# A change to a kernel

A Trainium2 kernel in raw Bass. Each change is traced through the code before it is run; then its result is given, and at the end why.

## The inputs

From the reference program:

~~~python
kernel_name = 'mk_prb_d1_jaxref_r8_9ae71d'
_drawn_inputs = setup_inputs
def setup_inputs(seed: int=0):
    np.random.seed(seed)
    _w = jnp.asarray
    def _L0_attn_setup():
        import jax, jax.numpy as jnp
        import numpy as np
        IN_DIM = 128
        OUT_DIM = 128
        key = jax.random.key(seed)
        ks = jax.random.split(key, 7)
        B, S = (4, 256)
        x = jax.random.normal(ks[0], (B, S, IN_DIM), dtype=jnp.float32)
        s = 1.0 / np.sqrt(IN_DIM)
        Wk = jax.random.uniform(ks[1], (OUT_DIM, IN_DIM), minval=-s, maxval=s, dtype=jnp.float32)
        Wq = jax.random.uniform(ks[2], (OUT_DIM, IN_DIM), minval=-s, maxval=s, dtype=jnp.float32)
        Wv = jax.random.uniform(ks[3], (OUT_DIM, IN_DIM), minval=-s, maxval=s, dtype=jnp.float32)
        bk = jax.random.uniform(ks[4], (OUT_DIM,), minval=-s, maxval=s, dtype=jnp.float32)
        bq = jax.random.uniform(ks[5], (OUT_DIM,), minval=-s, maxval=s, dtype=jnp.float32)
        bv = jax.random.uniform(ks[6], (OUT_DIM,), minval=-s, maxval=s, dtype=jnp.float32)
        return {'x': x, 'Wk': Wk, 'bk': bk, 'Wq': Wq, 'bq': bq, 'Wv': Wv, 'bv': bv}
    _L0_attn_in = _L0_attn_setup()
    def _L0_ffn_setup():
        import jax, jax.numpy as jnp
        import numpy as np
        D_MODEL = 128
        D_HIDDEN = 512
        NUM_BANKS = 16
        NUM_SELECTED = 2
        key = jax.random.key(seed)
        ks = jax.random.split(key, 7)
        s = 0.02
        return {'tensor': jax.random.normal(ks[0], (4, 128, D_MODEL), dtype=jnp.float32), 'Wr': jax.random.normal(ks[1], (D_MODEL, NUM_BANKS), dtype=jnp.float32) * s, 'br': jnp.zeros((NUM_BANKS,), dtype=jnp.float32), 'W1': jax.random.normal(ks[2], (NUM_BANKS, D_MODEL, D_HIDDEN), dtype=jnp.float32) * s, 'b1': jnp.zeros((NUM_BANKS, D_HIDDEN), dtype=jnp.float32), 'W2': jax.random.normal(ks[3], (NUM_BANKS, D_HIDDEN, D_MODEL), dtype=jnp.float32) * s, 'b2': jnp.zeros((NUM_BANKS, D_MODEL), dtype=jnp.float32)}
    _L0_ffn_in = _L0_ffn_setup()
    _d = {'L0_attn_x': _L0_attn_in['x'], 'L0_attn_Wk': _L0_attn_in['Wk'], 'L0_attn_bk': _L0_attn_in['bk'], 'L0_attn_Wq': _L0_attn_in['Wq'], 'L0_attn_bq': _L0_attn_in['bq'], 'L0_attn_Wv': _L0_attn_in['Wv'], 'L0_attn_bv': _L0_attn_in['bv'], 'L0_ffn_Wr': _L0_ffn_in['Wr'], 'L0_ffn_br': _L0_ffn_in['br'], 'L0_ffn_W1': _L0_ffn_in['W1'], 'L0_ffn_b1': _L0_ffn_in['b1'], 'L0_ffn_W2': _L0_ffn_in['W2'], 'L0_ffn_b2': _L0_ffn_in['b2']}
    _x0 = _d['L0_attn_x']
    _d['L0_attn_x'] = jax.random.normal(jax.random.fold_in(jax.random.key(seed), 1), (2, 1024, 128), dtype=_x0.dtype)
    del _x0
    return _d
def setup_inputs(seed=0):
    import zlib
    import numpy as np
    out = dict(_drawn_inputs(seed))
    spreads = {'L0_ffn_br': (0.0, 0.617), 'L0_ffn_b1': (0.0, 0.8), 'L0_ffn_b2': (0.0, 0.621)}
    factors = {'L0_attn_bk': 64.0,
     'L0_attn_bq': 30.672,
     'L0_ffn_Wr': 3.811,
     'L0_ffn_W1': 7.095,
     'L0_ffn_W2': 5.466,
     'L0_attn_Wq': 3.09}
    for name, (base, spread) in spreads.items():
        noise = np.random.default_rng([zlib.crc32(name.encode()), seed]).standard_normal(out[name].shape)
        drawn = base * np.exp(spread * noise) if base else spread * noise
        out[name] = jnp.asarray(drawn.astype(out[name].dtype))
    for name, factor in factors.items():
        out[name] = (out[name] * factor).astype(out[name].dtype)
    return out
~~~

## The kernel

This version passes the check below. Parts that the changes do not touch are left out, as marked.

~~~python
import itertools
from contextlib import ExitStack
import concourse.bass as bass
from concourse import mybir
ALU = mybir.AluOpType
ACT = mybir.ActivationFunctionType
AX = mybir.AxisListType
F32 = mybir.dt.float32
F16 = mybir.dt.float16
BF16 = mybir.dt.bfloat16
I32 = mybir.dt.int32
U32 = mybir.dt.uint32
P = 128
HUGE = 3.0e38
def attention_and_top2_experts(nc, x, Wk, bk, Wq, bq, Wv, bv, Wr, br, W1, b1, W2, b2, out):
    B, S, D = x.shape
    E = Wr.shape[1]
    HID = W1.shape[2]
    K = 2
    NT = B * S // P
    TB = S // P
    NCH = HID // P
    TILES = K * NT + E - 1
    EPS = 1e-5
    SCALE = float(D) ** -0.5
    G = 4
    NG = NT // G
    TOP = 8
    assert D == P and HID == NCH * P and E <= 16
    ROW = D + 2
    TILE_COLS = TILES + 1
    LOST = 1 << 20
    WG = 4
    NW = E // WG
# ... lines 35 to 41 stand in the diff
    assert WORDS * IN_WORD == TILE_COLS
    NYL = 8
    TYL = NT // NYL
# ... lines 45 to 51 stand in the diff
    DVE_TILES = [(2, 3), (), (2, 3), (2, 3)]
    GATES = 13
# ... lines 54 to 59 stand in the diff
    with ExitStack() as ctx:
        def sb(name, shape, dt):
            return ctx.enter_context(nc.sbuf_tensor(name, shape, dt))
        def sem(name):
            return ctx.enter_context(nc.semaphore(name))
        xin = sb("xin", [P, NT, D], F32)
        rows = sb("rows", [P, NT, ROW], F32)
        xT = sb("xT", [P, NT * P], F32)
        qT = sb("qT", [P, NT * P], F32)
        kT = sb("kT", [P, NT * P], F32)
        v = sb("v", [P, NT, D], F32)
# ... lines 71 to 116 left out
        spread = sb("spread", [P, 2, TILE_COLS], F32)
        erow = sb("erow", [P, 2 * TILE_COLS + E + NYB], I32)
        sent_of = sb("sent_of", [P, 2, NYB], F32)
        sixteens = sb("sixteens", [P, IN_WORD], F32)
        weighted = sb("weighted", [P, WORDS, IN_WORD], F32)
        words = sb("words", [P, WORDS], I32)
        second = sb("second", [P, TILE_COLS], I32)
        pair = sb("pair", [P, TILE_COLS], I32)
        sumsq = sb("sumsq", [P, E], F32)
        floored = sb("floored", [P, E], F32)
# ... lines 127 to 136 left out
        rinv = sb("rinv", [P, NT], F32)
        tick = sb("tick", [P, 2, 480], F32)
        loaded = sb("loaded", [P, 1], F32)
        slots = sb("slots", [P, TILES, ROW], F32)
        slots_i = slots[:, :, :].rearrange("p t c -> p (t c)").bitcast(I32).rearrange("p (t c) -> p t c", t=TILES)
        flat_slots = slots[:, :, :].rearrange("p t c -> p (t c)")
        assert NT * K * D <= (E - 1) * HID
# ... lines 144 to 147 left out
        def early(n):
            a = taken[0]
            taken[0] += n
            assert taken[0] <= TILES * ROW
# ... lines 152 to 156 left out
        before = early_f16(P)
# ... lines 158 to 160 left out
        wvr = early(VR)
        pick = early(NT * TOP).bitcast(U32).rearrange("p (t n) -> p t n", n=TOP)
        pos = early(NT * E).rearrange("p (t e) -> p t e", e=E)
        keep = early_f16(E * G).rearrange("p (e t) -> p e t", e=E)
        chosen = early_f16(E * NT).rearrange("p (g e t) -> p g e t", g=NG, e=E)
        sofar = early_f16(E * NT).rearrange("p (g e t) -> p g e t", g=NG, e=E)
        hid_w, xslot_w = NHB * HID, NXS * D
        assert hid_w + xslot_w <= NT * P
        hid = xT[:, 0:hid_w].rearrange("p (s h) -> p s h", s=NHB)
        xslot = xT[:, hid_w:hid_w + xslot_w].bitcast(F16).rearrange("p (s a d) -> p s a d", s=NXS, a=2)
        diag = [a[:, :].rearrange("p (t s) -> p t s", s=P) for a in (qT, kT)]
        w1lo = w1[:, :, :].rearrange("p e h -> p (e h)").bitcast(F16).rearrange("p (e h) -> p e h", e=2 * E)
        pS = [ctx.enter_context(nc.psum_tensor(f"pS{n}", [P, 1024], F32)) for n in range(2)]
# ... lines 174 to 179 stand in the diff
            both = pS[1] if g == 1 else pOO
            return both[:, :].rearrange("p (a c) -> p a c", a=2)[:, :, 0:2 * VR].rearrange("p a (b c) -> p a b c", b=2)
        def pQ(n):
            return pA(n % 2) if n < NG else pA(1 if n == NG + 1 else 3)
        x_in = [sem(f"x_in{g}") for g in range(NG)]
        wv_in = sem("wv_in")
        wr_in = sem("wr_in")
        wqk_in = sem("wqk_in")
        brb_in = sem("brb_in")
        bqk_in = sem("bqk_in")
        b1_in = sem("b1_in")
        b2_in = sem("b2_in")
        bv_in = sem("bv_in")
        w1_in = [sem(f"w1_in{n}") for n in range(NW)]
        w2_in = [sem(f"w2_in{n}") for n in range(NW)]
        blank_sent = sem("blank_sent")
        rows_sent = sem("rows_sent")
        slots_in = [sem(f"slots_in{n}") for n in range(len(XG) - 1)]
        y_sent = [sem(f"y_sent{n}") for n in range(NYB)]
        pairs_in = [sem(f"pairs_in{n}") for n in range(NYL)]
        out_sent = sem("out_sent")
        ident_made = sem("ident_made")
# ... lines 202 to 207 stand in the diff
        wT_copied = sem("wT_copied")
        var_done = sem("var_done")
        std_done = sem("std_done")
        nbias_done = sem("nbias_done")
        xn_act = sem("xn_act")
        xn_pool = sem("xn_pool")
        xT_done = sem("xT_done")
        xT_copied = sem("xT_copied")
        xn_dve = sem("xn_dve")
        values_done = sem("values_done")
        lg_read = sem("lg_read")
        total_read = sem("total_read")
        sofar_done = sem("sofar_done")
        ranks_done = sem("ranks_done")
        slotrow_done = sem("slotrow_done")
        spread_done = sem("spread_done")
        erow_made = sem("erow_made")
        erow_done = sem("erow_done")
# ... lines 226 to 231 left out
        v_copied = sem("v_copied")
# ... lines 233 to 235 left out
        scale_done = sem("scale_done")
# ... lines 237 to 246 left out
        o_done = sem("o_done")
        o_read = sem("o_read")
        pair_done = sem("pair_done")
# ... lines 250 to 268 left out
        def sums_of(c):
            return pA(TILES + c)[:, 0:TYL * D]
        def words_on(engine):
            _, got = nc.values_load_multi_w_load_instructions(
                words[0:1, :], engines=[engine], min_val=0, max_val=16 ** IN_WORD - 1,
                skip_runtime_bounds_check_because="sums of numbers below 16")
            return got
        def expert_of(got, j):
            return got[j // IN_WORD] // 16 ** (j % IN_WORD) % 16
        def groups_until(t):
            return sum(-(-(u % TB + 1) // G) for u in range(t))
        def chunk_of(j):
            return [n for n, a in enumerate(XG) if a <= j][-1]
# ... lines 282 to 289 left out
        def _(sp):
            def load_x(g):
                sp.dma_start(xin[:, G * g:G * g + G, :], x_v[:, G * g:G * g + G, :]).then_inc(x_in[g], 16)
# ... lines 293 to 295 left out
            sp.dma_start(wvr[:, D:VR], Wr).then_inc(wr_in, 16)
# ... lines 297 to 303 left out
            for n in range(NW):
                here = slice(WG * n, WG * n + WG)
                sp.dma_start(w1[:, here, :], w1_v[:, here, :]).then_inc(w1_in[n], 16)
            for n in range(NW):
                here = slice(WG * n, WG * n + WG)
                sp.dma_start(w2[:, here, :], w2_v[:, here, :]).then_inc(w2_in[n], 16)
# ... lines 310 to 313 left out
            def rows_from(a, z):
                for b in range(a, z, IDS):
                    _, got = nc.values_load_multi_w_load_instructions(
                        erow[0:1, b:min(b + IDS, z)], engines=[mybir.EngineType.SP], min_val=0, max_val=E * REGION - P,
                        skip_runtime_bounds_check_because="the rows of the experts' regions")
                    yield from got
            sp.wait_ge(erow_done, 1)
            sp.wait_ge(blank_made, 1)
            for row in rows_from(2 * TILE_COLS, 2 * TILE_COLS + E):
                sp.dma_start(slots_dram[bass.ds(row, P), :], blank.bitcast(I32)).then_inc(blank_sent, 16)
            first_rows = list(rows_from(TILE_COLS, TILE_COLS + IDS))
            sp.wait_ge(proj_done, 2 * NG)
            sp.wait_ge(values_done, NG)
            sp.wait_ge(slotrow_done, NG)
            sp.wait_ge(blank_sent, 16 * E)
            sp.wait_ge(rows_sent, 16 * K * NT)
            for j, row in enumerate(itertools.chain(first_rows, rows_from(TILE_COLS + IDS, TILE_COLS + TILES))):
                sp.dma_start(slots_i[:, j, :], slots_dram[bass.ds(row, P), :]).then_inc(slots_in[chunk_of(j)], 16)
            sp.wait_ge(sent_done, 1)
            _, sent = nc.values_load_multi_w_load_instructions(
                erow[0:1, 2 * TILE_COLS + E:2 * TILE_COLS + E + NYB], engines=[mybir.EngineType.SP], min_val=16,
                max_val=16 * (TILES // NYB + 1))
# ... lines 336 to 339 left out
            for n, c in enumerate(DONE):
                here = slice(TYL * c, TYL * c + TYL)
                sp.wait_ge(res_done, n + 1)
                sp.dma_start(out_v[:, here, :], xin[:, here, :]).then_inc(out_sent, 16)
            for n in range(NYB):
                sp.wait_ge(y_sent[n], 16 * len(range(n, TILES, NYB)))
            sp.wait_ge(out_sent, 16 * NYL)
        @block.gpsimd
        def _(pool):
            made = [0]
            def step(ins):
                made[0] += 1
                ins.then_inc(pool_step, 1)
                pool.wait_ge(pool_step, made[0])
# ... lines 354 to 378 left out
            pool.tensor_copy(tileno[:, :], tileno_i[:, :]).then_inc(consts, 1)
            step(pool.memset(causal[:, :], 0.0))
            pool.affine_select(out=causal[:, S - P:], in_=causal[:, S - P:], compare_op=ALU.is_ge, fill=-HUGE,
                               base=0, pattern=[[-1, P]], channel_multiplier=1).then_inc(consts, 1)
            def normalise(g):
                pool.wait_ge(nbias_done, g + 1)
                for t in (G * g + i for i in POOL_TILES[g]):
                    ins = pool.tensor_scalar(rows[:, t, 0:D], xin[:, t, :], rstd[:, t:t + 1], nbias[:, t:t + 1],
                                             ALU.mult, ALU.add)
                ins.then_inc(xn_pool, 1)
# ... lines 389 to 394 stand in the diff
                pool.wait_ge(slotrow_done, g + 1)
# ... lines 396 to 405 stand in the diff
                                        oob_is_err=False).then_inc(y_sent[j % NYB], 16)
# ... lines 407 to 412 stand in the diff
            act.wait_ge(ident_made, 1)
            def std_of(g):
                act.wait_ge(var_done, g + 1)
                nc.scalar.activation(std[:, G * g:G * g + G], mv[:, G * g:G * g + G, 1], ACT.Sqrt,
                                     bias=epsc[:, :]).then_inc(std_done, 1)
            def normalise(g):
                act.wait_ge(nbias_done, g + 1)
                for t in (G * g + i for i in ACT_TILES[g]):
                    ins = nc.scalar.activation(rows[:, t, 0:D], xin[:, t, :], ACT.Identity, bias=nbias[:, t:t + 1],
                                               scale=rstd[:, t:t + 1])
# ... lines 423 to 426 left out
            def v_copy(g):
                act.wait_ge(lg_read, g + 1)
                nc.scalar.copy(v[:, G * g:G * g + G, :].rearrange("p (a b) d -> p a b d", b=2),
                               values_of(g)[:, :, :, 0:D]).then_inc(v_copied, 1)
# ... lines 431 to 468 left out
            def high(e):
                act.wait_ge(scale_done, 1)
                nc.scalar.activation(w1hi[:, e, :], w1[:, e, :], ACT.Copy,
                                     scale=wscale[:, e:e + 1]).then_inc(whi_done, 1)
            def softmax(t):
                n = (t % TB + 1) * P
# ... lines 475 to 479 left out
            def probsT_copy(t):
                u = groups_until(t)
                n = min(t % TB + 1, G) * P
                act.wait_ge(pt_done, u + 1)
                if t >= 2:
                    act.wait_ge(o_done, t - 1)
# ... lines 486 to 506 left out
            for j in range(TILES):
# ... lines 508 to 514 left out
                for c in range(NCH):
                    here = slice(c * P, (c + 1) * P)
                    ins = nc.scalar.activation(hid[:, j % NHB, here], pA(j)[:, here], ACT.Relu, bias=bias_of[c])
# ... lines 518 to 529 left out
        def _(dve):
            made = [0]
            def step(ins):
                made[0] += 1
                ins.then_inc(dve_step, 1)
                dve.wait_ge(dve_step, made[0])
            def moments(g):
                dve.wait_ge(x_in[g], 16)
                for t in range(G * g, G * g + G):
                    ins = dve.bn_stats(stats[:, t, :], xin[:, t, :])
# ... lines 540 to 543 left out
            def inverse_std(g):
                here = slice(G * g, G * g + G)
                dve.wait_ge(std_done, g + 1)
                step(dve.reciprocal(rstd[:, here], std[:, here]))
                dve.scalar_tensor_tensor(out=nbias[:, here], in0=mv[:, here, 0], scalar=-1.0, in1=rstd[:, here],
                                         op0=ALU.mult, op1=ALU.mult).then_inc(nbias_done, 1)
            def normalise(g):
                dve.wait_ge(nbias_done, g + 1)
                for t in (G * g + i for i in DVE_TILES[g]):
                    ins = dve.tensor_scalar(rows[:, t, 0:D], xin[:, t, :], rstd[:, t:t + 1], nbias[:, t:t + 1],
                                            ALU.mult, ALU.add)
                ins.then_inc(xn_dve, 1)
            def logits(g):
                here = slice(G * g, G * g + G)
                dve.wait_ge(values_done, g + 1)
                dve.tensor_tensor(lg[:, here, :].rearrange("p (a b) e -> p a b e", b=2), values_of(g)[:, :, :, D:VR],
# ... lines 560 to 569 left out
            def choose(g):
                here = slice(G * g, G * g + G)
                dve.tensor_tensor(rows_u[:, here, D + 1], pick[:, here, 0], pick[:, here, 0], ALU.bitwise_or)
                for k in range(K):
                    ins = dve.tensor_tensor(oh[:, k, here, :], expert_no[:, None, :].broadcast_to([P, G, E]),
                                            pick[:, here, k:k + 1].broadcast_to([P, G, E]), ALU.is_equal)
                step(ins)
                step(dve.tensor_tensor(chosen[:, g, :, :].rearrange("p e t -> p t e"), oh[:, 0, here, :],
                                       oh[:, 1, here, :], ALU.add))
                dve.tensor_tensor_scan(flat(sofar[:, g, :, :]), flat(keep[:, :, :]), flat(chosen[:, g, :, :]), 0.0,
                                       ALU.mult, ALU.add).then_inc(sofar_done, 1)
# ... lines 581 to 587 stand in the diff
                dve.wait_ge(sofar_done, g + 1)
                step(dve.tensor_tensor(pos[:, here, :], sofar[:, g, :, :].rearrange("p e t -> p t e"),
                                       base[:, None, :].broadcast_to([P, G, E]), ALU.add))
                step(dve.tensor_tensor(at[:, :, here, :], oh[:, :, here, :],
                                       pos[:, None, here, :].broadcast_to([P, K, G, E]), ALU.mult))
                with nc.allow_low_precision(reason="whole numbers"):
                    dve.tensor_reduce(slotrow[:, :, here], at[:, :, here, :], AX.X, ALU.add).then_inc(slotrow_done, 1)
            def flat(a):
                return a.rearrange("p e t -> p (e t)")
            for n in range(IN_WORD):
                dve.memset(sixteens[:, n:n + 1], float(16 ** n))
# ... lines 599 to 610 left out
            rank(0)
# ... lines 612 to 626 left out
            def sent_tiles():
# ... lines 628 to 631 left out
                dve.tensor_scalar(erow[:, 2 * TILE_COLS + E:2 * TILE_COLS + E + NYB], sent_of[:, 0, :],
                                  -float(1 << 23), 16.0, ALU.add, ALU.mult).then_inc(sent_done, 1)
            def experts_of_tiles():
                dve.tensor_tensor(erow[:, 2 * TILE_COLS:2 * TILE_COLS + E], total[:, :], regions[:, 1, :], ALU.add)
# ... lines 636 to 640 left out
                step(dve.tensor_tensor(starts[:, :], own[:, :], start[:, :], ALU.mult))
                step(dve.tensor_reduce(row0[:, :], starts[:, :], AX.X, ALU.add))
            def first_rows():
                step(dve.scalar_tensor_tensor(out=rowf[:, 0:1], in0=expertf[:, :], scalar=float(REGION), in1=tilerow[:, :],
                                              op0=ALU.mult, op1=ALU.add))
                step(dve.scalar_tensor_tensor(out=rowf[:, 1:2], in0=row0[:, :], scalar=-float(P), in1=rowf[:, 0:1],
                                              op0=ALU.mult, op1=ALU.add))
                step(dve.tensor_tensor(row0[:, :], rowf[:, 1:2], limit[:, :], ALU.min))
                dve.tensor_tensor(spread[:, 0, :], ident[:, 0:TILE_COLS], expertf[:, 0:1].broadcast_to([P, TILE_COLS]),
                                  ALU.mult)
                dve.tensor_tensor(spread[:, 1, :], ident[:, 0:TILE_COLS], row0[:, 0:1].broadcast_to([P, TILE_COLS]),
# ... lines 652 to 662 stand in the diff
            def gates():
                dve.wait_ge(ex_done, 1)
                step(dve.tensor_reduce(exsum[:, :], ex[:, :, :], AX.X, ALU.add))
                step(dve.reciprocal(gate[:, 0, :], exsum[:, :]))
                dve.tensor_tensor(gate[:, 1, :], gate[:, 0, :], gap[:, :], ALU.mult).then_inc(gates_done, 1)
            def tables():
                dve.wait_ge(scale_done, 1)
                dve.wait_ge(b1_in, 16)
                dve.tensor_scalar(unscale[:, :].bitcast(I32), wscale[:, :].bitcast(I32), -1.0, float(254 << 23),
                                  ALU.mult, ALU.add)
                dve.tensor_tensor(b1t[:, :, :], b1raw[:, :, :], wscale[:, :, None].broadcast_to([P, E, NCH]),
# ... lines 674 to 680 stand in the diff
                dve.tensor_scalar(wscale[:, :].bitcast(I32), pw[:, :], -1.0, float((254 + 13) << 23), ALU.mult,
                                  ALU.add).then_inc(scale_done, 1)
            def low(e):
                dve.wait_ge(whi_done, e + 1)
                dve.wait_ge(scale_done, 1)
                dve.scalar_tensor_tensor(out=w1lo[:, 2 * e, :], in0=w1[:, e, :], scalar=wscale[:, e:e + 1],
                                         in1=w1hi[:, e, :], op0=ALU.mult, op1=ALU.subtract).then_inc(wlo_done, 1)
            def row_max(t):
                n = (t % TB + 1) * P
                dve.wait_ge(s_done, t + 1)
                dve.tensor_tensor_reduce(out=pS[t % 2][:, 0:n], in0=pS[t % 2][:, 0:n], in1=causal[:, S - n:],
                                         scale=-SCALE, scalar=HUGE, op0=ALU.add, op1=ALU.min,
                                         accum_out=negm[:, t:t + 1]).then_inc(max_done, 1)
            def probsT_copy(t):
                if t % TB + 1 > G:
                    n = (t % TB + 1 - G) * P
                    dve.wait_ge(pt_done, groups_until(t) + 2)
                    if t >= 2:
                        dve.wait_ge(o_done, t - 1)
                    dve.tensor_copy(probsT[t % 2][:, 1, 0:n], pT[1][:, 0:n]).then_inc(pt_dve, 1)
            def inverse_sum(t):
                dve.wait_ge(exp_done, t + 1)
                dve.reciprocal(rinv[:, t:t + 1], rsum[:, t:t + 1]).then_inc(rinv_done, 1)
# ... lines 704 to 713 stand in the diff
            row_max(2)
            choose(2)
            for t in range(NT - 1):
                if t >= 1:
                    inverse_sum(t - 1)
                    attended(t - 1)
                probsT_copy(t + 1)
                if t == 7:
# ... lines 722 to 729 stand in the diff
                    largest(3)
                if t == 4:
                    choose(3)
                if t == 5:
                    rank(3)
                    tiles_of_experts()
                if t == 6:
                    experts_of_tiles()
                if t == 7:
                    rows_of_tiles()
                if t == 11:
                    scales()
                if t == 12:
                    tables()
                for e in LOW.get(t, ()):
                    low(e)
            for t in range(NT - LAST, NT):
                inverse_sum(t)
# ... lines 748 to 755 stand in the diff
            def slot_parts(j):
                dve.wait_ge(xs_done, j + 1)
                if j >= NXS:
                    dve.wait_ge(l1_done, j - NXS + 1)
                step(dve.tensor_copy(xslot[:, j % NXS, 0, :], pT[j % 2][:, 0:D]))
                dve.tensor_tensor(xslot[:, j % NXS, 1, :], pT[j % 2][:, 0:D], xslot[:, j % NXS, 0, :],
                                  ALU.subtract).then_inc(xs_lo, 1)
            def y_of(j):
                e = dve.snap(expert_of(got, j), min_val=0, max_val=E - 1)
                factor = unscale[:, bass.ds(e, 1)]
# ... lines 766 to 770 left out
                    dve.wait_ge(y_sent[j % NYB], 16 * (j // NYB))
                dve.scalar_tensor_tensor(out=ybuf[:, j % NYB, :], in0=pO[j % 2][:, 0:D], scalar=factor, in1=bias,
                                         op0=ALU.mult, op1=ALU.add).then_inc(y_done, 1)
            def add_bias(g):
                here = slice(G * g, G * g + G)
                dve.tensor_tensor(xin[:, here, :], xin[:, here, :], bvt[:, None, :].broadcast_to([P, G, D]),
                                  ALU.add).then_inc(biased, 1)
            dve.wait_ge(erow_done, 1)
            dve.wait_ge(words_done, 1)
            got = words_on(mybir.EngineType.DVE)
# ... lines 781 to 787 stand in the diff
            dve.wait_ge(o_read, NT)
            for j in range(TILES):
                if j >= 2:
# ... lines 791 to 798 stand in the diff
                    gaps()
                if j == GATES + 2:
                    gates()
                if j == GATES + 3:
                    sent_tiles()
                if j in ADDS:
                    add_bias(ADDS.index(j))
            y_of(TILES - 2)
            y_of(TILES - 1)
            def combine(c, tiles):
                dve.wait_ge(pairs_in[c], 16)
                for t in tiles:
                    ins = dve.scalar_tensor_tensor(out=xin[:, t, :], in0=pairs[:, t, 0, :], scalar=gate[:, 0, t:t + 1],
                                                   in1=xin[:, t, :], op0=ALU.mult, op1=ALU.add)
                step(ins)
                for t in tiles:
                    ins = dve.scalar_tensor_tensor(out=xin[:, t, :], in0=pairs[:, t, 1, :], scalar=gate[:, 1, t:t + 1],
                                                   in1=xin[:, t, :], op0=ALU.mult, op1=ALU.add)
                return ins
            def add_sums(c):
                a, z = summed(c)
                dve.wait_ge(sum_done, c + 1)
                dve.tensor_tensor(xin[:, a:z, :], sums_of(c)[:, 0:(z - a) * D].rearrange("p (t d) -> p t d", d=D),
                                  xin[:, a:z, :], ALU.add).then_inc(res_done, 1)
            dve.wait_ge(biased, NG)
# ... lines 824 to 831 left out
        def _(pe):
# ... lines 833 to 839 left out
                pe.wait_ge(xn_dve, max(g, 1))
                if g >= 2:
                    pe.wait_ge(xT_copied, g - 1)
                for i in range(G):
                    ins = pe.transpose(pT[g % 2][:, i * P:(i + 1) * P], rows[:, G * g + i, 0:D], ident[:, :])
                ins.then_inc(xT_done, 1)
            def values(g):
                pe.wait_ge(xT_copied, g + 1)
                if g == 0:
                    pe.wait_ge(wr_in, 16)
# ... lines 850 to 867 stand in the diff
                ins = pe.matmul(bank[:, 0:E], before[:, :], counts[g], start=(g == 0), stop=True)
                if g == NG - 1:
                    for n in range(NG):
                        ins = pe.matmul(bank[:, E:2 * E], ones16[:, :], counts[n], start=(n == 0), stop=(n == g))
                ins.then_inc(ranks_done, 1)
            def project_qk(n):
                g, which = n // 2, n % 2
                if n in (2, 3):
                    pe.wait_ge(qk_copied, n - 1)
                if n == 5:
# ... lines 878 to 897 left out
            ranks(0)
# ... lines 899 to 904 left out
            def tile_rows(bank):
                pe.wait_ge(spread_done, 1)
                pe.matmul(bank[:, 0:2 * TILE_COLS], ones[:, :], spread[:, :, :].rearrange("p n t -> p (n t)"),
                          start=True, stop=True).then_inc(erow_made, 1)
            def weight_sums(bank):
                pe.wait_ge(sq_done, E)
                pe.matmul(bank[:, 0:E], ones[:, :], sumsq[:, :], start=True, stop=True).then_inc(sums_done, 1)
            def scores(t):
                n = (t % TB + 1) * P
# ... lines 914 to 917 left out
                if t == 1:
                    pe.wait_ge(v_copied, 2)
                if t in (G, G + 1):
                    pe.wait_ge(qk_copied, 6 if t == G else 8)
                at = t // TB * S
# ... lines 923 to 927 left out
            def probs_transposes(t):
                pe.wait_ge(exp_done, t + 1)
                if t >= 1:
                    pe.wait_ge(pt_act, t)
                    second = sum(u % TB + 1 > G for u in range(t))
                    if second:
                        pe.wait_ge(pt_dve, second)
                for a in range(0, t % TB + 1, G):
                    for j in range(a, min(a + G, t % TB + 1)):
                        ins = pe.transpose(pT[a // G][:, (j - a) * P:(j - a + 1) * P],
                                           probs[:, t % 2, j * P:(j + 1) * P], ident[:, :])
                    ins.then_inc(pt_done, 1)
            def attend(t):
                i = t % TB
# ... lines 942 to 963 stand in the diff
                    pe.wait_ge(total_read, 1)
                    tile_rows(bank)
                if t == 10:
                    pe.wait_ge(erow_done, 1)
# ... lines 968 to 973 stand in the diff
            scores(2)
            project_qk(5)
            for t in range(NT - 1):
                probs_transposes(t + 1)
                if t + 3 < NT:
                    scores(t + 3)
                if t < 2:
                    project_qk(6 + t)
                if t < NT - LAST:
                    attend(t)
                carry(t)
            ids = {}
            def slot_transpose(j):
                if j in XG:
                    n = XG.index(j)
                    pe.wait_ge(slots_in[n], 16 * (XG[n + 1] - XG[n]))
                if j < 2:
                    pe.wait_ge(pt_act, NT)
                    pe.wait_ge(pt_dve, sum(u % TB + 1 > G for u in range(NT)))
# ... lines 993 to 1000 left out
            def addresses(j):
                if j < TILES:
                    ids[j] = pe.snap(expert_of(got, j), min_val=0, max_val=E - 1)
                    for c in range(NCH):
                        for w in first_weights(j, c):
                            pe.lower_ap(w, for_matmul_weights=True)
                if j >= 2:
                    for c in range(NCH):
                        pe.lower_ap(second_weights(j - 2, c))
# ... lines 1010 to 1024 left out
            def result(r):
                pe.wait_ge(relu_done, r + 1)
                if r >= 2:
                    pe.wait_ge(y_done, r - 1)
                else:
                    pe.wait_ge(o_read, NT)
                    pe.wait_ge(scale_done, 1)
                for c in range(NCH):
                    ins = pe.matmul(pO[r % 2][:, 0:D], hid[:, r % NHB, c * P:(c + 1) * P], second_weights(r, c),
                                    start=(c == 0), stop=(c == NCH - 1))
                ins.then_inc(l2_done, 1)
            for n in range(NW):
                pe.wait_ge(w2_in[n], 16)
            pe.wait_ge(words_done, 1)
            got = words_on(mybir.EngineType.PE)
            attend(NT - 2)
# ... lines 1041 to 1058 stand in the diff
            pe.wait_ge(relu_done, TILES)
            pe.wait_ge(diag_done, K * NDIAG)
            for c in range(NPE):
                pe.wait_ge(pairs_in[c], 16)
                a, z = summed(c)
                for t in range(a, z):
                    i = t - a
                    for k in range(K):
                        ins = pe.matmul(sums_of(c)[:, i * D:(i + 1) * D], diag[k][:, t, :], pairs[:, t, k, :],
                                        start=(k == 0), stop=(k == K - 1))
                ins.then_inc(sum_done, 1)
# ... lines 1070 to 1086 left out
~~~

## The check

Each version is built for the chip and then run in the instruction-level simulator with its race detector on. The run must end, and the outputs must be finite and agree with the reference within bounds. A version can fail by a data race, a semaphore race, a deadlock, NaN or inf, wrong values, a read of memory that it has not written, or a refusal by the build. The simulator fills memory that was never written with NaN and refuses most reads of bytes that still belong to an earlier tile. The race detector takes semaphore waits and drains, with what follows from them, as order. Queue order serves between TensorE's matmuls and transposes, except in the row-tile case below; on another engine it does not order a compute instruction's write after an earlier compute instruction's read, whatever the distance. It also counts as data races, when nothing orders them, two engines on one PSUM bank and 32-partition quadrant, reads included; two matmuls from different row tiles of one tiling mode into one bank and quadrant; and two Pool instructions in which different Q7 cores both read or both write the same 16 partitions, the cores being counted from each operand's start partition. A wait on an engine's compute instruction covers its earlier compute instructions. Most reads of SBUF or PSUM bytes last written under another tensor's name are refused, padding included.

## Change 1, to the kernel above

~~~diff
--- before.py
+++ after.py
@@ -35,7 +35,8 @@
     NHB, NYB, NXS, NPB = 3, 6, 4, 4
     AHEAD = 3
     CLOSE = 5
-    XG = [0, 2, 4, 8, 12, 24, 36, TILES]
+    XG = [0, 1, 2, 3, 4, 8, 12, 24, 36, TILES]
+    PG = [0, 4, 8, 12, 24, 36, TILES]
     IDS = 12
     IN_WORD = 6
     WORDS = TILE_COLS // IN_WORD
@@ -45,7 +46,7 @@
     NDIAG = NT // 2
     NPE = NDIAG // TYL
     LAST = 2
-    FIRST = 4
+    FIRST, SECOND = 4, 6
     WARM_UP = 7
     ACT_TILES = [(0,), (0, 1), (0, 1), (0, 1)]
     POOL_TILES = [(1,), (2, 3), (), ()]
@@ -54,6 +55,8 @@
     DIAGS = GATES + 4
     ADDS = [GATES + 5 + 2 * g for g in range(NG)]
     VR = D + E
+    BESIDE = 2 * VR
+    assert BESIDE + 2 * TILE_COLS <= 512
     REGION = B * S + P
     slots_dram = nc.dram_tensor("slots_dram", (E * REGION, ROW), I32).ap()
     pairs_dram = nc.dram_tensor("pairs_dram", (NT * P * K, D), F32).ap()
@@ -174,6 +177,7 @@
         pT = [ctx.enter_context(nc.psum_tensor(f"pT{n}", [P, 512], F32)) for n in range(2)]
         pOO = ctx.enter_context(nc.psum_tensor("pOO", [P, 1024], F32))
         pO = [pOO[:, 512 * n:512 * n + 512] for n in range(2)]
+        pR = pO[1][:, BESIDE:512]
         def pA(n):
             return pS[n % 4 // 2][:, 512 * (n % 2):512 * (n % 2) + 512]
         def values_of(g):
@@ -202,6 +206,7 @@
         blank_made = sem("blank_made")
         consts = sem("consts")
         pool_step = sem("pool_step")
+        spaced = sem("spaced")
         room_made = sem("room_made")
         dve_step = sem("dve_step")
         wT_done = sem("wT_done")
@@ -389,6 +394,7 @@
             normalise(0)
             normalise(1)
             pool.wait_ge(xn_pool, 2)
+            sets = 0
             for g in range(NG):
                 pool.wait_ge(xn_act, g + 1)
                 pool.wait_ge(xn_dve, max(g, 1))
@@ -396,10 +402,13 @@
                 for k, t in itertools.product(range(K), range(G * g, G * g + G)):
                     pool.indirect_dma_start(slots_dram, bass.IndirectOffsetOnAxis(ap=slotrow[:, k, t:t + 1], axis=0),
                                             rows_i[:, t, :], None).then_inc(rows_sent, 16)
-                    step(pool.memset(tick[:, 0, 0:256], 0.0))
+                    if sets >= 2:
+                        pool.wait_ge(spaced, sets - 1)
+                    pool.memset(tick[:, sets % 2, 0:256], 0.0).then_inc(spaced, 1)
+                    sets += 1
             for j in range(TILES):
-                if j in XG:
-                    pool.wait_ge(pair_done, XG.index(j) + 1)
+                if j in PG:
+                    pool.wait_ge(pair_done, PG.index(j) + 1)
                 pool.wait_ge(y_done, j + 1)
                 pool.indirect_dma_start(pairs_dram, bass.IndirectOffsetOnAxis(ap=pair[:, j:j + 1], axis=0),
                                         ybuf[:, j % NYB, :], None, bounds_check=NT * P * K - 1,
@@ -407,6 +416,8 @@
                 if j < TILES - CLOSE:
                     if j >= 2:
                         pool.wait_ge(room_made, j - 1)
+                    else:
+                        pool.wait_ge(spaced, sets - 1 + j)
                     pool.memset(tick[:, j % 2, :], 0.0).then_inc(room_made, 1)
         @block.scalar
         def _(act):
@@ -581,7 +592,7 @@
             def rank(g):
                 here = slice(G * g, G * g + G)
                 dve.wait_ge(ranks_done, g + 1)
-                bank = pO[1]
+                bank = pR
                 step(dve.tensor_tensor(base[:, :], bank[:, 0:E], regions[:, 0, :], ALU.add))
                 if g == NG - 1:
                     dve.tensor_copy(total[:, :], bank[:, E:2 * E]).then_inc(total_read, 1)
@@ -652,11 +663,11 @@
                                   ALU.mult).then_inc(spread_done, 1)
             def rows_of_tiles():
                 dve.wait_ge(erow_made, 1)
-                step(dve.tensor_tensor(weighted[:, :, :], pO[1][:, 0:TILE_COLS].rearrange("p (w n) -> p w n", n=IN_WORD),
+                step(dve.tensor_tensor(weighted[:, :, :], pR[:, 0:TILE_COLS].rearrange("p (w n) -> p w n", n=IN_WORD),
                                        sixteens[:, None, :].broadcast_to([P, WORDS, IN_WORD]), ALU.mult))
                 with nc.allow_low_precision(reason="whole numbers below 2 to the 24"):
                     dve.tensor_reduce(words[:, :], weighted[:, :, :], AX.X, ALU.add).then_inc(words_done, 1)
-                dve.tensor_copy(erow[:, 0:2 * TILE_COLS], pO[1][:, 0:2 * TILE_COLS]).then_inc(erow_done, 1)
+                dve.tensor_copy(erow[:, 0:2 * TILE_COLS], pR[:, 0:2 * TILE_COLS]).then_inc(erow_done, 1)
             def gaps():
                 dve.tensor_tensor(ex[:, :, :], lg[:, :, :], top[:, :, 0:1].broadcast_to([P, NT, E]), ALU.subtract)
                 dve.tensor_tensor(gap[:, :], top[:, :, 1], top[:, :, 0], ALU.subtract).then_inc(gap_done, 1)
@@ -674,7 +685,7 @@
                                   ALU.mult).then_inc(tables_done, 1)
             def scales():
                 dve.wait_ge(sums_done, 1)
-                step(dve.tensor_scalar(floored[:, :], pO[1][:, 0:E], 2.0 ** -100, None, ALU.max))
+                step(dve.tensor_scalar(floored[:, :], pR[:, 0:E], 2.0 ** -100, None, ALU.max))
                 step(dve.tensor_scalar(expo[:, :], floored[:, :].bitcast(I32), 1, None, ALU.logical_shift_right))
                 step(dve.tensor_scalar(expo2[:, :], expo[:, :], float(127 << 22), None, ALU.add))
                 step(dve.tensor_scalar(pw[:, :], expo2[:, :], 0xFF << 23, None, ALU.bitwise_and))
@@ -704,10 +715,11 @@
             def attended(t):
                 dve.wait_ge(rinv_done, t + 1)
                 dve.wait_ge(o_done, t + 1)
-                dve.scalar_tensor_tensor(out=xin[:, t, :], in0=pO[t == NT - 1][:, 0:D], scalar=rinv[:, t:t + 1],
+                dve.scalar_tensor_tensor(out=xin[:, t, :], in0=pO[t % 2][:, 0:D], scalar=rinv[:, t:t + 1],
                                          in1=xin[:, t, :], op0=ALU.mult, op1=ALU.add).then_inc(o_read, 1)
             row_max(0)
             row_max(1)
+            rank(1)
             logits(3)
             largest(2)
             probsT_copy(0)
@@ -722,8 +734,6 @@
                     first_rows()
                 if t + 3 < NT:
                     row_max(t + 3)
-                if t == 0:
-                    rank(1)
                 if t == 1:
                     rank(2)
                 if t == 2:
@@ -748,8 +758,10 @@
             attended(NT - 2)
             low(2)
             def pairs_of(n):
-                here = slice(XG[n], XG[n + 1])
-                dve.wait_ge(slots_in[n], 16 * (XG[n + 1] - XG[n]))
+                here = slice(PG[n], PG[n + 1])
+                for m, a in enumerate(XG[:-1]):
+                    if PG[n] <= a < PG[n + 1]:
+                        dve.wait_ge(slots_in[m], 16 * (XG[m + 1] - a))
                 step(dve.tensor_tensor(second[:, here], slots_i[:, here, D + 1], erow[:, here], ALU.not_equal))
                 dve.tensor_tensor(pair[:, here], slots_i[:, here, D], second[:, here],
                                   ALU.bitwise_or).then_inc(pair_done, 1)
@@ -781,7 +793,6 @@
             slot_parts(0)
             slot_parts(1)
             attended(NT - 1)
-            pairs_of(0)
             dve.wait_ge(tables_done, 1)
             dve.wait_ge(b2_in, 16)
             dve.wait_ge(bv_in, 16)
@@ -791,8 +802,10 @@
                     y_of(j - 2)
                 for i in range(j + AHEAD if j else 2, min(j + AHEAD + 1, TILES)):
                     slot_parts(i)
-                if j + 1 in XG[1:-1]:
-                    pairs_of(XG.index(j + 1))
+                if j == 1:
+                    pairs_of(0)
+                if j + 1 in PG[1:-1]:
+                    pairs_of(PG.index(j + 1))
                 for e in LOW_LATE.get(j, ()):
                     low(e)
                 if j == GATES:
@@ -850,18 +863,15 @@
                     pe.wait_ge(wT_copied, 1)
                 if g >= 2:
                     pe.wait_ge(v_copied, 1 if g == 2 else g)
-                if g == 2:
-                    pe.wait_ge(slotrow_done, 1)
                 for i in range(G):
                     t = G * g + i
                     ins = pe.matmul(values_of(g)[:, i // 2, i % 2, :], xT[:, t * P:(t + 1) * P], wvr, start=True, stop=True)
                 ins.then_inc(values_done, 1)
             def ranks(g):
                 pe.wait_ge(sofar_done, g + 1)
-                pe.wait_ge(v_copied, 1 if g == 0 else NG)
                 if g >= 1:
                     pe.wait_ge(slotrow_done, g)
-                bank = pO[1]
+                bank = pR
                 counts = [sofar[:, n, :, G - 1] for n in range(g + 1)]
                 for n in range(g):
                     pe.matmul(bank[:, 0:E], ones16[:, :], counts[n], start=(n == 0), stop=False)
@@ -942,22 +952,22 @@
                 pe.wait_ge(pt_act, t + 1)
                 if i + 1 > G:
                     pe.wait_ge(pt_dve, sum(u % TB + 1 > G for u in range(t + 1)))
-                if t >= 1:
-                    pe.wait_ge(o_read, t)
+                if t >= 2:
+                    pe.wait_ge(o_read, t - 1)
                 else:
                     pe.wait_ge(v_copied, NG)
                 weigh(t, 0, i + 1).then_inc(o_done, 1)
             def weigh(t, a, z):
                 i = t % TB
-                bank = pO[t == NT - 1]
+                bank = pO[t % 2]
                 for j in range(a, z):
                     ins = pe.matmul(bank[:, 0:D], probsT[t % 2][:, j // G, j % G * P:(j % G + 1) * P],
                                     v[:, t // TB * TB + j, :], start=(j == 0), stop=(j == i))
                 return ins
             def carry(t):
-                bank = pO[1]
-                if t < 2:
-                    ranks(t + 1)
+                bank = pR
+                if t == 1:
+                    ranks(2)
                 if t == 5:
                     ranks(3)
                 if t == 7:
@@ -968,6 +978,7 @@
                     weight_sums(bank)
             scores(0)
             scores(1)
+            ranks(1)
             values(3)
             project_qk(4)
             probs_transposes(0)
@@ -1041,18 +1052,24 @@
             addresses(0)
             pe.wait_ge(pt_act, NT)
             pe.wait_ge(pt_dve, sum(u % TB + 1 > G for u in range(NT)))
-            pe.wait_ge(scale_done, 1)
+            pe.wait_ge(o_read, NT - 2)
             weigh(NT - 1, 0, FIRST)
+            addresses(1)
+            addresses(2)
             slot_transpose(0)
+            weigh(NT - 1, FIRST, SECOND)
             slot_transpose(1)
-            weigh(NT - 1, FIRST, TB).then_inc(o_done, 1)
+            weigh(NT - 1, SECOND, TB).then_inc(o_done, 1)
             for j in range(TILES):
+                if j == TILES - 1:
+                    result(j - 2)
                 hidden(j)
-                if j >= 2:
+                if 2 <= j < TILES - 1:
                     result(j - 2)
                 for i in range(j + AHEAD if j else 2, min(j + AHEAD + 1, TILES)):
                     slot_transpose(i)
-                addresses(j + 1)
+                if j >= 2:
+                    addresses(j + 1)
             result(TILES - 2)
             addresses(TILES + 1)
             result(TILES - 1)
~~~

### Trace

1. The hunks, in order.
- `XG` gains chunks at 1 and 3; `PG` is the old list without 2, for `pair_done`. This touches the `slots_in` semaphores.
- `SECOND = 6` is a split point of the last weigh. `BESIDE = 2 * VR` = 288, and `pR = pO[1][:, 288:512]` is a view inside PSUM bank `pO[1]`.
- Pool: new semaphore `spaced`; the `tick` memsets alternate halves.
- `rank`, `rows_of_tiles`, `scales`, `ranks` and `carry` move to `pR`.
- `attended` and `weigh` use `pO[t % 2]`, and `attend` waits `o_read` at t - 1.
- `rank(1)` and `ranks(1)` move ahead of the loops.
- `pairs_of` follows `PG`, and its first call moves to j == 1.
- `values(2)` loses its `slotrow_done` wait; `ranks` loses its `v_copied` wait.
- PE tail: `o_read` NT - 2 replaces `scale_done`, the weigh has three pieces, `addresses` 1 and 2 come early, and `result(TILES - 3)` goes before `hidden(TILES - 1)`.

2. Do the chunk lists agree? TILES = 2*16 + 15 = 47, TILE_COLS = 48. `XG` has 9 chunks, so 9 semaphores, and `chunk_of(j)` maps 0, 1, 2, 3 to chunks 0 to 3. `slot_transpose(0)` waits 16*(1-0) = 16, and at j = 4 it waits 64. `pairs_of(0)` covers m = 0..3, waiting 16 on each; `pairs_of(5)` covers 36..47 with 176. `PG` bounds are all `XG` bounds, so the counts are exact.

3. Can Pool starve on `pair_done`? Pool at j = 0 wants 1. DVE gives it at j == 1, before `y_of(0)` at j == 2, and the wait on `y_sent` in `y_of` cannot bind before tile 6 with NYB = 6. Later calls come at j = 3, 7, 11, 23, 35, in order. No cycle appears.

4. Is `tick` overwritten without order? 32 spacing memsets run. Set s waits `spaced >= s - 1`, so set s - 2, the last user of that half, is complete. Then j = 0 waits 31 (set 30, half 0), j = 1 waits 32 (set 31, half 1), and j = 2 waits `room_made` 1. All start at partition 0, so each core stays on its own partitions. The 256 columns fit in 480.

5. Are the columns of `pR` apart from the other tenants? `values_of` takes columns 0..287 of each bank, `pR` begins at 288, and its largest use, 96 columns, ends at 384. Attention takes 0..127. No bytes overlap. The bank is shared, however: the Trainium skill's PSUM page says a collision goes by bank and quadrant, not by address, with TensorE writes against a VectorE read included. Every pair of two different engines on `pO[1]` therefore needs a wait.

6. `has_written` on the shared bank: each `start=True` clears bits bank-wide. PE issues each group in `pO[1]` whole before the next. The weigh of t = 15 is split, but only `slot_transpose` (into `pT`) and addresses come between its pieces. No partial sum is lost.

7. The early reads. `rank(1)` on DVE precedes `logits(3)`. `attend(1)` waits `v_copied` NG, which needs `lg_read` 4, so it comes after `rank(1)`. That closes.

8. `ranks(2)` in carry(1), against `attended(1)` reading `pO[1]`: DVE runs `rank(2)` at t = 1, which waits `ranks_done` 3, and only at t = 2 runs `attended(1)`. `attend(3)` waits `o_read` 2, after both. `ranks(3)` in carry(5) has the same shape: `rank(3)` comes before `attended(5)`, and `attend(7)` waits `o_read` 6.

9. `tile_rows` in carry(7): DVE at t = 7 runs `first_rows`, then `rows_of_tiles`, which waits `erow_made`, and `attended(7)` follows at t = 8. `attend(9)` waits `o_read` 8, so it is after those reads.

10. `weight_sums` in carry(10) breaks the parity. PE has just done `attend(10)` in `pO[0]`, after waiting `o_read` 9, which is `attended(8)`. The reader of `pO[1]` still outstanding is `attended(9)`, at the start of DVE's t = 10. `weight_sums` waits only `erow_done` (t = 7) and `sq_done`, whose producer is left out. The printed lines order this pair neither way, though `sq_done` could carry an order not seen here.

11. The other end of that transfer: `scales()` at DVE t = 11 reads `pR[:, 0:E]`, bank `pO[1]`. What stops `attend(11)`, which writes `pO[11 % 2]` = `pO[1]`? Its waits are `pt_act` 12 and `o_read` 10; i = 3 gives no `pt_dve` wait. `o_read` 10 is `attended(9)`, at DVE t = 10. DVE at t = 11 runs `inverse_sum(10)`, `attended(10)`, `probsT_copy(12)`, `row_max(14)`, then `scales`. So `o_read` 10 precedes the read and does not cover it.

12. Could the left-out lines supply the order? `row_max(14)` waits `s_done` 15, that is `scores(14)`, which PE issues in its t = 11 trip before `attend(11)`. Hence nothing PE waits for up to `scores(14)` can depend on `scales`, or the two would deadlock. `pt_act` 12 is already waited in `probs_transposes(12)`, earlier still. After `scores(14)` only the printed waits of `attend(11)` remain, and neither depends on `scales`. In the other direction, `scales` waits `sums_done` 1 from carry(10), and DVE does not wait `o_done` 12 until `attended(11)` at t = 12. The pair is unordered on every schedule: a TensorE write and a VectorE read on all four quadrants of one bank.

13. The remaining places. `values(2)` lost its wait against `rank(0)`, and `ranks(0)` and `ranks(1)` lost theirs against `v_copy`, which reads `pO[1]` on ACT. `values(2)` still waits `v_copied` 1 and `xT_copied` 3. The neighbouring lines (878 to 904, ACT's order) are left out, so these stay possible conflicts only.

14. The tail: `weigh(15)` writes `pO[1]` after `o_read` 14, which is `attended(13)`, later on DVE than `scales` at t = 11. `result(0)` waits `o_read` NT. At j = 46, `result(44)` waits `relu_done` 45 and `y_done` 43, both from earlier trips. `addresses(1)` and `addresses(2)` lower what the loop formerly lowered at j = 0 and 1. No hang shows.

15. Weighing: steps 2 to 4, 6 to 9 and 14 close. Step 12 is a bank conflict fixed by printed lines alone; step 10 and step 13 are likely or possible ones of the same class, met earlier. No byte is overwritten, so the numbers would probably come out right, and the detector is what should object. The forecast is a data race by PSUM bank conflict on `pO[1]`.

Verdict before the run: it fails with a data race (chance of passing: 4 in 100).

### Result

The version failed with a data race.

~~~text
PsumBankConflict: PSUM bank conflict (core 0): PE WRITE(pOO) and the earlier Activation READ(pOO) both use PSUM bank 7, partitions 0-31, and nothing orders them: the earlier instruction is Activation instruction #11 and engine PE is only synchronized with Activation instructions through #9.
Prior Instruction I-1138 : ACT TensorCopy wait:S[lg_read]>=1 out=[dt.float32@v_set:[[2048, 128], [1, 512]]] in=[dt.float32@pOO_set:[[1024, 128], [512, 2], [144, 2], [1, 128]]]  update:S[v_copied]++1
Current Instruction I-4510 :  PE Matmult wait:S[sofar_done]>=1 out=[dt.float32@pOO_set+800:[[1024, 128], [1, 16]]] in=[dt.float16@slots_set+3367:[[12220, 128], [4, 16]], dt.float16@slots_set+452:[[12220, 128], [1, 128]]] start_tensor_calc=True stop_tensor_calc=True tile_size=(128, 128) tile_position=(0, 0)  update:S[ranks_done]++1
~~~

## Trying a fix

Step 13: PE I-4510 is `ranks(0)`, ACT I-1138 is `v_copy(0)`, bank 7; its `v_copied` wait was dropped. Restore it, with 3 for `ranks(1)`. Order `values(2)` and `values(3)` after `rank(0)` and `rank(1)`. Steps 10 and 12: `weight_sums` belongs in carry(11).

~~~diff
--- before.py
+++ after.py
@@ -864,4 +864,5 @@
                 if g >= 2:
                     pe.wait_ge(v_copied, 1 if g == 2 else g)
+                    pe.wait_ge(slotrow_done, g - 1)
                 for i in range(G):
                     t = G * g + i
@@ -870,4 +871,5 @@
             def ranks(g):
                 pe.wait_ge(sofar_done, g + 1)
+                pe.wait_ge(v_copied, (1, 3, NG, NG)[g])
                 if g >= 1:
                     pe.wait_ge(slotrow_done, g)
@@ -974,5 +976,5 @@
                     pe.wait_ge(total_read, 1)
                     tile_rows(bank)
-                if t == 10:
+                if t == 11:
                     pe.wait_ge(erow_done, 1)
                     weight_sums(bank)
~~~

Each write to bank 7 now follows its last reader. `values(3)` already needed `v_copied` 3, and `rank(1)` needs only `ranks(1)` and earlier work, so no cycle shows. With `weight_sums` behind `attend(11)`, `scales` precedes `attended(11)`, and `attend(13)` waits for `o_read` 12; `row_max(14)` already required the earlier PE work of that trip. Left-out neighbours and the early `addresses` calls remain the risk, a modest one. Chance of passing: 82 in 100.

The patched version passed the check.

The pass confirms that the patched waits clear the reported pair and that no deadlock follows; the patched version was not run on a chip. The patch cures the fault and keeps `pR` and the alternating banks. Two of its waits ask for more than the bank does: `values(2)` and `values(3)` wait for the whole of `rank(0)` and `rank(1)`, though the bank needs only their reads. The `NG` entries repeat what `attend(0)` already awaited. The hunks at `values` and `weight_sums` were not tested alone.

## Why change 1 failed

The deciding rule, from the check and the Trainium skill's PSUM page, is that conflicts go by bank and quadrant, so the move to `pR` separates columns and nothing else. Before the change, the `v_copied` wait in `ranks` protected these lines. `sofar_done` says nothing of ACT's copy.

A chip can be harmed too: that page says a TensorE write meeting a ScalarE read raises `PSUM_COLLISION`, and colliding reads mostly get wrong data.

The trace in hindsight. The forecast rested on step 12, `attend(11)` against `scales`; another pair was reached first. Recounted, step 12 holds, though no run showed that pair.

Step 13 named the real pair but left it among "possible conflicts only", citing left-out lines. The kernel before the change settles part of that doubt: its `values(2)` waits `slotrow_done` 1, which comes from `rank(0)` and so needs `ranks(0)` first. The `v_copied` wait in `values(2)` therefore came too late to help `ranks(0)`.

Step 7's "That closes" was too wide: it tested `attend(1)` alone. `values(3)` writes both banks of `pOO` right after `ranks(1)` on PE, and its printed waits, `xT_copied` 4 and `v_copied` 3, do not cover DVE's read in `rank(1)`. The patched version adds `slotrow_done` 2 there. Step 10 rested on `sq_done`, whose producer is left out. Moving `weight_sums` removes the question, since `attend(11)` has by then waited `o_read` 10, which `attended(9)` gives.

To carry over. When a change moves a PSUM result to other columns of the same bank and drops waits on the bank's other readers, check each dropped wait by bank and quadrant: disjoint columns do not replace it.
